# A change to a kernel

A Trainium2 kernel in raw Bass. Each change is traced through the code before it is run; then its result is given, and at the end why.

## The inputs

From the reference program:

~~~python
kernel_name = 'mk_gnn_resnorm_d4_gnn_r16_839b92'
~~~

The reference program's inputs, by name, type and shape:

~~~text
x: float32 [6250, 256]
src: int32 [106250]
dst: int32 [106250]
edge_weight: float32 [106250]
L0_gnn_w_self: float32 [256, 256]
L0_gnn_w_neigh: float32 [256, 256]
L1_gnn_W1: float32 [3, 256, 256]
L1_gnn_b1: float32 [3, 256]
L1_gnn_W2: float32 [3, 256, 256]
L1_gnn_b2: float32 [3, 256]
L1_gnn_eps: float32 [3]
L1_gnn_gamma: float32 [3, 256]
L1_gnn_beta: float32 [3, 256]
L2_gnn_W_gc: float32 [256, 256]
L2_gnn_b_gc: float32 [256]
L2_gnn_W_res: float32 [256, 256]
L2_gnn_b_res: float32 [256]
L2_gnn_Wg: float32 [256, 64]
L2_gnn_bg: float32 [64]
L2_gnn_w1: float32 [64, 256, 512]
L2_gnn_b1: float32 [64, 512]
L2_gnn_w2: float32 [64, 512, 256]
L2_gnn_b2: float32 [64, 256]
L2_gnn_gamma: float32 [256]
L2_gnn_beta: float32 [256]
L3_gnn_weight: float32 [256, 256]
L3_gnn_learnable_diag: float32 [256]
L3_gnn_bias: float32 [256]
~~~

## The kernel

This version passes the check below. Parts that the changes do not touch are left out, as marked.

~~~python
import itertools
import concourse.bass as bass
from concourse import mybir
from contextlib import ExitStack
N = 6250
E = 106250
D = 256
P = 128
NT = -(-N // P)
LAST = N - (NT - 1) * P
NPAD = NT * P
QT = 4
NQ = -(-NT // QT)
QW = QT * D
# ... lines 15 to 24 left out
PASSES = 6
# ... lines 26 to 29 left out
HID = 512
CAP = 1024
MB = 4
MC = -(-((2 * N + (P - 1) * NE) // P) // MB) * MB
# ... lines 34 to 37 left out
def general(nc, ctx, a, out, PS):
    f32, i32, u32, bf16 = mybir.dt.float32, mybir.dt.int32, mybir.dt.uint32, mybir.dt.bfloat16
    ALU, ACT, AX = mybir.AluOpType, mybir.ActivationFunctionType, mybir.AxisListType
    DS = bass.DynSlice
# ... lines 42 to 44 left out
    def sem(name):
        s = ctx.enter_context(nc.semaphore(f"general_{name}"))
        numbers.append(s.num)
        return s
# ... lines 49 to 55 left out
    X = sb("X", NT * D)
    Hb = sb("Hb", NT * D)
    ACC = sb("ACC", NT * D)
    ring = sb("ring", 4 * QW)
    pick = sb("pick", 2 * QW)
    REC = sb("REC", NCH * 4)
    TTS = [sb(f"TT{b}", NCH, i32) for b in range(2)]
    WA = sb("WA", 2 * 2 * D)
    VEC = sb("VEC", 4 * D)
# ... lines 65 to 91 left out
    ET = TTS[0][:, 0:MC]
    def bank(b, w=512, off=0):
        return PS[:, b * 512 + off:b * 512 + off + w]
    Z = ring[:, 0:2 * QW]
# ... lines 96 to 100 left out
    s_lot = [sem(f"record_lot{j}_loaded") for j in range(2)]
# ... lines 102 to 114 left out
    s_dve = sem("vector_steps")
# ... lines 116 to 159 left out
    s_wl = [sem(f"expert_weights{j}_loaded") for j in range(MB)]
    s_xl = [sem(f"expert_rows{j}_loaded") for j in range(MB)]
# ... lines 162 to 166 left out
    s_yc = sem("expert_outputs_copied")
# ... lines 168 to 193 left out
    GW = NT * NE
    LOG, OH1, OH2, MM = (Hb[:, n * GW:(n + 1) * GW] for n in range(4))
    W1B = [Hb[:, j * 2048:j * 2048 + 1024] for j in range(MB)]
    W2B = [Hb[:, j * 2048 + 1024:j * 2048 + 2048] for j in range(MB)]
    HT = [Hb[:, 8192 + j * 512:8704 + j * 512] for j in range(MB)]
    B1T0 = 10240
    B1T = Hb[:, B1T0:B1T0 + 256]
    B2B = [Hb[:, 10496 + j * 256:10752 + j * 256] for j in range(MB)]
    XSB, XTB, YB = ([ring[:, (m * MB + j) * 256:(m * MB + j + 1) * 256] for j in range(MB)] for m in range(3))
# ... lines 203 to 208 left out
    def wait(e, s, value):
        e.wait_ge(s, value)
        if not isinstance(value, int):
            e.sem_inc(s_idle, 1)
    class Steps:
        def __init__(self, e, s):
            self.e, self.s, self.at, self.n, self.alone = e, s, 0, 0, False
        def link(self, ins):
            ins.then_inc(self.s, 1)
            self.at = self.at + 1
            self.n += 1
            wait(self.e, self.s, self.at) if self.alone else self.e.wait_ge(self.s, self.at)
            self.alone = False
# ... lines 222 to 235 left out
        last = NT - (NQ - 1) * QT
# ... lines 237 to 256 left out
    def load_values(e, row, c, w, most):
        return nc.values_load_multi_w_load_instructions(
            row[0:1, c:c + w] if fixed(c) else row[0:1, DS(c, w)], engines=(e.engine,), min_val=0, max_val=most,
            skip_runtime_bounds_check_because="the row's numbers are clamped where it is made")[1]
# ... lines 261 to 278 left out
    w1_rows = a["L2_gnn_w1"].rearrange("e d h -> (e d) h")
    w2_rows = a["L2_gnn_w2"].rearrange("e h d -> (e h) d")
    SQ = VEC[:, 0:D]
# ... lines 282 to 301 left out
    def expert_products(pe):
        mm = nc.tensor.matmul
# ... lines 304 to 325 left out
        def hidden(g, j, c):
            pe.wait_ge(s_xt, c + 1)
            pe.wait_ge(s_wl[j], g * 48 + 48)
# ... lines 329 to 335 left out
        def output(j, c):
            pe.wait_ge(s_g, c + 1)
            if not (fixed(c) and c == 0):
                pe.wait_ge(s_yc, c)
            for m in range(4):
                mm(bank(1, D), HT[j][:, m * P:(m + 1) * P], W2B[j][:, m * D:(m + 1) * D], start=m == 0, stop=False)
            mm(bank(1, D), ones[0:1, :], B2B[j][0:1, :], start=False, stop=True).then_inc(s_y, 1)
# ... lines 343 to 361 left out
    def expert_scalar(act, S, normalise):
        fn = nc.scalar.activation
# ... lines 364 to 370 left out
        fn(B1T, bank(2, 4 * NE), ACT.Copy).then_inc(s_b1c, 1)
        act.wait_ge(s_b1c, 1)
        for g, j, c in chunks(act):
            if j == 0:
                experts = load_values(act, ET, c, MB, NE - 1)
            wait(act, s_h, c + 1)
            if not (fixed(c) and c < MB):
                wait(act, s_y, c - (MB - 1))
# ... lines 379 to 382 left out
        for q, nt, _ in groups(act):
            wait(act, s_cen, q + 1)
            if not (fixed(q) and q == 0):
                wait(act, s_bnm, q + 1)
            fn(Z[:, 0:nt * D], part(ACC, q, nt), ACT.Square).then_inc(s_csq, 1)
# ... lines 388 to 391 left out
    def expert_vector(dve, V, statistics):
# ... lines 393 to 422 left out
        v.tensor_scalar(nchb[0:NE, :], ones[0:NE, :], col[0:NE, 1:2], float(P), ALU.mult, ALU.mult).then_inc(s_route, 1)
# ... lines 424 to 455 left out
        for g, j, c in chunks(dve):
# ... lines 457 to 461 left out
            v.tensor_copy(YB[j], bank(1, D)).then_inc(s_yc, 1)
# ... lines 463 to 477 left out
        v.tensor_scalar(VEC[:, 2 * D:3 * D], bank(1, D), 1.0 / N, LN_EPS, ALU.mult, ALU.add).then_inc(s_bns, 1)
# ... lines 479 to 490 left out
    def general_sp(sp):
# ... lines 492 to 527 left out
        sp.dma_start(X[0:LAST, (NT - 1) * D:NT * D], a["x"][(NT - 1) * P:N, :]).then_inc(s_x, 16)
# ... lines 529 to 536 left out
        def store_rows(k):
            for q, nt, _ in groups(sp):
                src = Z[:, QW:QW + nt * D] if k == 3 else part(Hb if k in (1, 2) else X, q, nt)
                sp.wait_ge(s_fin, q + NQ * k + 1)
                if k == PASSES - 1 and fixed(q) and q == NQ - 1:
                    sp.dma_start(out[(NT - 1) * P:N, :], src[0:LAST, :]).then_inc(s_out, 16)
# ... lines 543 to 546 left out
        for k in range(4):
            store_rows(k)
            weights(k + 1)
            if k == 0:
                sp.wait_ge(s_pos[1], 1)
                sp.dma_start(pend, Hb[:, 8 * EW:12 * EW]).then_inc(s_pend, 16)
            if k == 1:
                xz = xs_dram[0:MC * P, :].rearrange("(p r) d -> p r d", p=P)
                for r in range(0, MC, NT):
                    w = min(NT, MC - r)
                    sp.dma_start(xz[:, r:r + w, :], VEC[:, 3 * D:4 * D].unsqueeze(1).broadcast_to((P, w, D))).then_inc(s_zero, 16)
# ... lines 558 to 560 left out
        def store_outputs(j, c):
            rows = ys_dram[c * P:(c + 1) * P, :] if fixed(c) else ys_dram[DS(c * P, P), :]
            sp.dma_start(rows, YB[j]).then_inc(s_ys[j], 16)
        for g, j, c in chunks(sp):
# ... lines 565 to 569 left out
            sp.dma_start(XSB[j], xs_dram[c * P:(c + 1) * P, :] if fixed(c) else xs_dram[DS(c * P, P), :]).then_inc(s_xl[j], 16)
            if not (fixed(g) and g == 0):
                sp.wait_ge(s_yc, c - (MB - 1))
                store_outputs(j, c - MB)
            sp.dma_start(W1B[j].rearrange("p (k n) -> p k n", k=2),
                         w1_rows[DS(e * D, D), :].rearrange("(k p) n -> p k n", p=P)).then_inc(s_wl[j], 16)
            sp.dma_start(W2B[j].rearrange("p (k n) -> p k n", k=4),
                         w2_rows[DS(e * HID, HID), :].rearrange("(k p) n -> p k n", p=P)).then_inc(s_wl[j], 16)
            sp.dma_start(B2B[j][0:1, :], a["L2_gnn_b2"][DS(e, 1), :]).then_inc(s_wl[j], 16)
        for j in range(MB):
            sp.wait_ge(s_yc, MC - MB + j + 1)
# ... lines 581 to 593 left out
    def general_pool(pool):
# ... lines 595 to 613 left out
        def scatter_half(i, h):
            wait(pool, s_staged, i * 2 + h + 1)
# ... lines 616 to 623 left out
        def lot_round(k, i):
            r = i * 2 + sum(LOTS[:k])
            for b in range(2):
                if not (fixed(r) and r == 0):
                    wait(pool, s_win[b], (i + sum(LOTS[:k]) // 2) * (16 * ROUND))
                src = pend[:, (r + b) * W:(r + b + 1) * W] if fixed(r) else pend[:, DS((r + b) * W, W)]
                pool.dma_start(LOT[:, b * W:(b + 1) * W], src).then_inc(s_lot[b], 16)
            for b in range(2):
                wait(pool, s_lot[b], (i + sum(LOTS[:k]) // 2) * 16 + 16)
# ... lines 633 to 641 left out
        def gather_half(k, i, h, first):
            n = i * 2 + NH * k + h
            wait(pool, s_stage, n + 1)
            if not (first and k == 0):
                wait(pool, s_prod, n - 1)
# ... lines 647 to 650 left out
        def prepare(k, q, nt):
            if not (fixed(q) and q == 0):
                wait(pool, s_t, q + NQ * k)
# ... lines 654 to 670 left out
        for k in range(PASSES):
            if k == 5:
                expert_moves(pool, lot_rounds)
            if k:
                wait(pool, s_tab, 16 * NQ * k)
# ... lines 676 to 694 left out
        mm = nc.tensor.matmul
# ... lines 696 to 817 left out
    def general_act(act):
        S = Steps(act, s_act)
        fn = nc.scalar.activation
        def stage_scatter(i, h):
            if not (fixed(i) and i == 0):
                wait(act, s_scat[h], i * (16 * HALF))
# ... lines 824 to 826 left out
            fn(STG[:, h * HALF * 4:(h + 1) * HALF * 4], src, ACT.Copy).then_inc(s_staged, 1)
# ... lines 828 to 838 left out
        def stage_gather(k, i, h, first):
            if not (first and k == 0):
                wait(act, s_prod, i * 2 + NH * k + h - 1)
            c = i * ROUND + h * HALF
            src = RECV[:, c:c + HALF, 0] if fixed(c) else RECV[:, DS(c, HALF), 0]
            fn(IDX[:, h * HALF:(h + 1) * HALF], src, ACT.Copy).then_inc(s_stage, 1)
# ... lines 845 to 854 left out
        def normalise(key, q, nt, dst, second=0):
# ... lines 856 to 858 left out
            wait(act, s_rs, n)
# ... lines 860 to 895 left out
        def late(k, q, nt):
            if k in (0, 5):
                normalise(k, q, nt, part(X, q, nt)).then_inc(s_fin, 1)
            elif k < 4:
                normalise(k, q, nt, U).then_inc(s_ln, 1)
                if k == 3:
                    S.link(normalise(3, q, nt, part(X, q, nt), 1))
                    if not (fixed(q) and q == 0):
                        wait(act, s_tab, q * 16 + 16 * NQ * 3)
# ... lines 905 to 931 left out
    def general_dve(dve):
        V = Steps(dve, s_dve)
# ... lines 934 to 966 left out
        def chunk_tiles(V, b):
# ... lines 968 to 973 left out
            v.tensor_scalar(nchb[0:NT, :], ones[0:NT, :], col[0:NT, 1:2], float(P), ALU.mult, ALU.mult).then_inc(s_cnt[b], 1)
# ... lines 975 to 984 left out
        def slots(V, b, hi):
# ... lines 986 to 1041 left out
        def add_half(k, i, h, more=True):
# ... lines 1043 to 1046 left out
            for j, t in enumerate(at_tile):
# ... lines 1048 to 1052 left out
                v.tensor_tensor(ACC[:, DS(t, D)], ACC[:, DS(t, D)], PS[:, slot * D:(slot + 1) * D], ALU.add).then_inc(s_acc, 1)
# ... lines 1054 to 1081 left out
        def consume(k, q, nt):
            dve.wait_ge(s_mm, q + NQ * k + 1)
            if k == 4:
# ... lines 1085 to 1087 left out
                v.tensor_copy(at(Hb, q * (QT * NE), nt * NE), bank(6, nt * NE)).then_inc(s_lgc, 1)
# ... lines 1089 to 1105 left out
            if k in (1, 2, 3):
# ... lines 1107 to 1110 left out
                if k < 3:
                    v.tensor_scalar(part(Hb, q, nt), U[:, 0:nt * D], 0.0, None, ALU.max).then_inc(s_fin, 1)
# ... lines 1113 to 1167 left out
WT = 18
# ... lines 1169 to 1173 left out
GC = 3
GT = WT // GC
SLOTS = 9
MORE = 3
RING = (SLOTS + MORE) // GC
# ... lines 1179 to 1181 left out
DENSE = [t for t in range(NT - 2) if t * STORED // (NT - 2) != (t + 1) * STORED // (NT - 2)]
ND = len(DENSE)
DENSE_PASSES = (1, 2, 3, 4)
WEIGHTED = {0: DENSE[1:16:2], 5: sorted(DENSE[1::2] + DENSE[6:7])}
SPARSE = [[t for t in range(NT) if t not in (DENSE if k in DENSE_PASSES else WEIGHTED[k])] for k in range(PASSES)]
GROUPS = [GT * len(SPARSE[k]) for k in range(PASSES)]
GBASE = [sum(GROUPS[:k]) for k in range(PASSES + 1)]
DSTEPS = GT * (len(SPARSE[1]) - 2)
# ... lines 1190 to 1192 left out
BINNED = [(0, t) for t in DENSE] + [(1 if j < SORTED1 else 3, t) for j, t in enumerate(SPARSE[1])]
BIN_AT = [APART * i for i in range(ND)] + [3 + 11 * (i % SORTED1) for i in range(NT - ND)]
BUILT = [(0, t) for t in DENSE] + [(5, t) for t in WEIGHTED[5]]
PACE = GT * (NT - len(WEIGHTED[5])) // len(WEIGHTED[5]) - 1
# ... lines 1197 to 1208 left out
assert len(HEAD_AT) == HEAD
AW = max(b - a for a, b in zip(QB, QB[1:])) * P // 4
XB = sorted({b for a, e in zip(QB, QB[1:]) for b in (a, (a + e + 1) // 2)} | {NT})
XN = len(XB) - 1
XA = 3
XW = max(b - a for a, b in zip(XB, XB[1:])) * P
RP = 2 * D
HST = RP + 2
# ... lines 1217 to 1220 left out
RBG = -(-NT // 3)
BIN = 64
# ... lines 1223 to 1234 stand in the diff
def widened_at(k, e):
    i, x = divmod(e, XN)
# ... lines 1237 to 1243 left out
def _sequence(k):
    ends = [(GT * j + GT - 1, q, "sparse", j) for j, q in enumerate(SPARSE[k])]
    for i, q in enumerate(DENSE if k in DENSE_PASSES else WEIGHTED[k]):
# ... lines 1247 to 1250 left out
        if k in DENSE_PASSES:
            taken = {e for e, *_ in ends}
            last = next(e for e in itertools.count(last) if e % GT in (1, 3) and e not in taken)
        else:
            last += (2 - last) % GT
        ends.append((last, q, "dense" if k in DENSE_PASSES else "weighted", i))
    assert len({e for e, *_ in ends}) == NT
# ... lines 1258 to 1268 left out
    _p = len(RANKED) - 1
    RANKED.append(min(RANKED[-1] + 3, IN_ORDER[min(_p, NT) - 1] if _p else 0))
# ... lines 1271 to 1277 stand in the diff
    for _r in range(RBG):
        _stored = max(SEQ[_k - 1][PLACE[_k - 1][t]][0] for t in range(3 * _r, min(3 * _r + 3, NT))) + OFFSETS[_k - 1]["S"]
# ... lines 1280 to 1288 left out
assert NHG * HCH == NCH
ONES_AT = {4 + 2 * h: h for h in range(NHG)}
COUNT_AT = {g + 1: h for g, h in ONES_AT.items()}
assert max(COUNT_AT) < GROUPS[2]
# ... lines 1293 to 1299 left out
def gnn(nc, a, out):
# ... lines 1301 to 1303 left out
    DS = bass.DynSlice
    ctx = ExitStack()
    with ctx:
# ... lines 1307 to 1315 left out
        def sem(name):
            return fast.enter_context(nc.semaphore(name))
# ... lines 1318 to 1322 left out
        b5_dram = dram("bins_by_source", (P, 2 * NT * BC))
# ... lines 1324 to 1326 left out
        ys_dram = dram("expert_outputs", (MCR * P, D))
        a_dram = dram("dense_blocks", (ND, P, NT * P), u8)
        x2_dram = dram("second_outputs", (NPAD, D))
        base = -(-nc.sbuf_base // 32) * 32
        HH = sb("HH", 3 * NT * D)
        ACC, Hb, X = (HH[:, n * NT * D:(n + 1) * NT * D] for n in range(3))
        ring = sb("ring", 4 * QW)
        pick = sb("pick", 2 * QW + 64)
        more = sb("more", RING * GC * (HST + P) - 4 * QW - 2 * QW - 64)
        def rounded(name, at, cols):
            return nc.alloc_sbuf_tensor_at(name, [P, cols], f32r, offset=base + 4 * at)
        WIDE_AT = -(-PL // 8) * 8
        BB = -(-(WIDE_AT + XA * XW) // 8) * 8
        PLANES = rounded("plane_rows", 0, PL)
        WIDE = rounded("wide_blocks", WIDE_AT, XA * XW)
# ... lines 1342 to 1349 stand in the diff
        TU = sb("TU", 2 * D)
        HN = sb("HN", HNB * RP)
        HS = sb("HS", 2 * D)
# ... lines 1353 to 1375 left out
        IM = sb("IM", NE)
        lanei = sb("lanei", 1)
        trib = sb("trib", P, bf16)
# ... lines 1379 to 1384 stand in the diff
        assert MC + 2 * MCR + NE <= 2 * D
        nchb, trii, onesl, real = TM1[:, 0:P], TM1[:, P:2 * P], TZ[:, 0:P], tri[:, LAST:LAST + 1]
        s_const = sem("constants_made")
# ... lines 1388 to 1393 left out
        s_r = [sem(f"tile_edges{j}_loaded") for j in range(4)]
# ... lines 1395 to 1402 left out
        s_raw = [sem(f"bins_of_tile{j}_loaded") for j in range(2)]
# ... lines 1404 to 1406 left out
        s_cmp = sem("tiles_compacted")
        s_dve = sem("vector_steps")
# ... lines 1409 to 1420 left out
        s_xr = [sem(f"first_outputs{j}_loaded") for j in range(3)]
# ... lines 1422 to 1424 left out
        s_al = [sem(f"dense_part{j}_loaded") for j in range(QA)]
        s_ax = sem("dense_parts_widened")
        s_dq = sem("dense_parts_done")
        s_rl = [sem(f"plane_rows{j}_loaded") for j in range(3)]
# ... lines 1429 to 1432 left out
        s_hs = [sem(f"own_rows{j}_loaded") for j in range(2)]
        s_acc = [sem(f"second_outputs{j}_loaded") for j in range(len(ACC_PARTS) - 1)]
# ... lines 1435 to 1462 left out
        s_rk = sem("rank_products_done")
        s_pr = sem("tiles_routed")
# ... lines 1465 to 1471 stand in the diff
        s_here_w = sem("experts_whose_weights_are_here")
        s_w1 = sem("first_weights_copied")
# ... lines 1474 to 1476 left out
        s_yc = sem("expert_outputs_copied_and_one")
# ... lines 1478 to 1490 left out
        def bank(b, w=512, off=0):
            return PS[:, b * 512 + off:b * 512 + off + w]
# ... lines 1493 to 1502 left out
        AB = [HH[:, AB_AT + j * AW:AB_AT + (j + 1) * AW].bitcast(u8) for j in range(QA)]
        FE = [HH[:, AB_AT - (j + 1) * D:AB_AT - j * D] for j in range(2)]
        XR = [HH[:, AB_AT - (j + 3) * D:AB_AT - (j + 2) * D] for j in range(3)]
# ... lines 1506 to 1509 left out
        def ecols(n, dt=f32):
            v = HH[:, HB + n * EW:HB + (n + 1) * EW]
            return v.bitcast(dt) if dt != f32 else v
        HB = BB + 2 * NT * BC + 8 * WT + 3 * WT + 5 * WT // 2 + 2 * NT * (WT + 1) + 2 * NT + WT * BC * 5 // 2 + 8 * BC
        SRCI, OHI = ecols(0, i32), ecols(2, i32)
        SHI, SLO = ecols(1), ecols(0)
        assert HB + 3 * EW <= AB_AT
        spot, limit = [0], [PL]
        def scratch(cols, dt=f32):
            v = HH[:, spot[0]:spot[0] + cols]
# ... lines 1520 to 1551 left out
        OHC = OHCU[:, WT * P // 2:WT * P // 2 + WT * BC // 2].bitcast(bf16).rearrange("p (k c) -> p k c", k=WT)
# ... lines 1553 to 1557 left out
        MVFR = scratch(WT * BC * 5 // 2)
        MVF = MVFR.bitcast(bf16).rearrange("p (k f c) -> p k f c", f=5, c=BC)
        RANKS = MVFR[:, 0:WT * NT].rearrange("p (k s) -> p k s", k=WT)
        BINS = [scratch(4 * BC).rearrange("p (f c) -> p f c", f=4) for _ in range(2)]
        S0 = BB
        ENDS = HH[:, S0 + NCH * 4:S0 + NCH * 4 + 8].bitcast(i32)
        ENDH = HH[:, S0 + NCH * 4 + 8:S0 + NCH * 4 + 16]
        GE = HH[:, S0 + NCH * 4 + 16:S0 + NCH * 4 + 16 + ENDB * NT].rearrange("p (b t) -> p b t", b=ENDB)
        PADW = 173
        PADT = [HH[:, S0 + NCH * 4 + 512 + n * PADW:S0 + NCH * 4 + 512 + (n + 1) * PADW].bitcast(i32) for n in range(2)]
        GROW = HH[:, S0 + NCH * 4 + 1024:S0 + NCH * 4 + 1024 + P].bitcast(i32)
        GLT = HH[:, S0 + NCH * 4 + 1024 + P:S0 + NCH * 4 + 1024 + 2 * P]
        RIDX = HH[:, S0 + NCH * 4 + 1536:S0 + NCH * 4 + 1537].bitcast(u32)
        LIM = HH[:, S0 + NCH * 4 + 1537:S0 + NCH * 4 + 1538]
        SLOT = ring[:, 0:SLOTS * RS].rearrange("p (j d) -> p j d", d=RS)
        def slot_row(k, slot, lo, w):
            if k in DENSE_PASSES:
                return SLOTR[:, slot * HST + lo:slot * HST + lo + w]
            return SLOT[:, slot, lo:lo + w] if slot < SLOTS else more[:, (slot - SLOTS) * D + lo:(slot - SLOTS) * D + lo + w]
        def slot_pick(k, slot):
# ... lines 1578 to 1580 left out
            return pick[:, slot * P:(slot + 1) * P] if slot < SLOTS else more[:, at_more:at_more + P]
        CEN = [ring[:, 8 * D + j * D:9 * D + j * D] for j in range(4)]
        CSQ = [pick[:, j * D:(j + 1) * D] for j in range(4)]
        BROW = [pick[:, QW + j * D:QW + (j + 1) * D] for j in range(2)]
        BU = [ring[:, j * QW:(j + 1) * QW] for j in range(2)]
        BST, BMV, BSM = ([ring[:, 8 * D + j * 64 + lo:8 * D + j * 64 + lo + w] for j in range(2)] for lo, w in ((0, 24), (24, 8), (32, 16)))
        GW = NT * NE
# ... lines 1588 to 1592 left out
        RANKI, LANEI = (scratch(2 * NT, i32) for _ in range(2))
        LT, TOP, OFFB = scratch(NE), scratch(NE), scratch(NE // 2, bf16)
        RMUL = scratch(3 * 2 * NE)
# ... lines 1596 to 1611 stand in the diff
        CMV = HN[:, 0:3 * BC * WT].bitcast(bf16).rearrange("p (k f c) -> p k f c", f=6, c=WT)
        spot[0] = 0
        def packing(cols, dt=f32):
# ... lines 1615 to 1617 left out
        COC = packing(BC * WT // 2, bf16).rearrange("p (k c) -> p k c", c=WT)
        FLD = packing(3 * BC, bf16).rearrange("p (f k) -> p f k", f=6)
        LANE, COLUMN = packing(BC // 2, bf16), packing(BC // 2, bf16)
        PI = [packing(BC, i32) for _ in range(4)]
        POWN, PAT, PREST = (packing(BC) for _ in range(3))
        assert spot[0] <= NCH
        OWN5 = HH[:, BB + 2 * NT * BC + NCH:BB + 2 * NT * BC + NCH + NT * BC]
        RT = ring[:, GW:GW + 4 * NT]
        IDXC = ring[:, GW + 8 * NT:GW + 8 * NT + P].bitcast(u32)
        GI = ring[:, GW + 6 * NT:GW + 8 * NT].bitcast(u32)
        SQ = VEC[:, 0:D]
        def wait(e, s, value):
            e.wait_ge(s, value)
            if not isinstance(value, int):
                e.sem_inc(s_idle, 1)
        class Steps:
            def __init__(self, e, s):
                self.e, self.s, self.at, self.n, self.alone = e, s, 0, 0, False
            def link(self, ins):
                ins.then_inc(self.s, 1)
                self.at = self.at + 1
                self.n += 1
                wait(self.e, self.s, self.at) if self.alone else self.e.wait_ge(self.s, self.at)
                self.alone = False
            def loop(self, start, end, per):
# ... lines 1643 to 1646 left out
                assert self.n - n == per, (self.n - n, per)
# ... lines 1648 to 1650 left out
        def chunks(e):
            for c in range(MCR):
# ... lines 1653 to 1655 left out
        def at(buf, c, w=1):
            return buf[:, c:c + w] if fixed(c) else buf[:, DS(c, w)]
        def load_values(e, row, c, w, most):
            return nc.values_load_multi_w_load_instructions(
                row[0:1, c:c + w] if fixed(c) else row[0:1, DS(c, w)], engines=(e.engine,), min_val=0, max_val=most,
                skip_runtime_bounds_check_because="the row's numbers are clamped where it is made")[1]
        def bounded(e, row, c, w, most):
            return [e.value_load(row[0:1, n:n + 1], min_val=1, max_val=most) for n in range(c, c + w)]
# ... lines 1664 to 1784 left out
        w1_rows = a["L2_gnn_w1"].rearrange("e d h -> (e d) h")
        w2_rows = a["L2_gnn_w2"].rearrange("e h d -> (e h) d")
# ... lines 1787 to 1800 left out
        def _(sp):
# ... lines 1802 to 1845 left out
            for d0 in range(0, NT, 7):
                starts = load_values(sp, STI, d0, 7, FLEN - CAPT)
                for d in range(d0, d0 + 7):
                    if d >= 4:
                        sp.wait_ge(s_r[d % 4], 16 * (d // 4))
                    sp.dma_start(R[:, d], frows[:, DS(starts[d - d0], CAPT)].rearrange("f (p j) -> p f j", p=P)).then_inc(s_r[d % 4], 16)
                if d0 == 0:
                    sp.dma_start(tiles(X0[:, 0:(NT - 1) * D], NT - 1),
                                 a["x"][0:(NT - 1) * P, :].rearrange("(t p) d -> p t d", p=P)).then_inc(s_x, 16)
                    sp.dma_start(X0[0:LAST, (NT - 1) * D:NT * D], a["x"][(NT - 1) * P:N, :]).then_inc(s_x, 16)
# ... lines 1856 to 1858 left out
            def store_row(k, p):
# ... lines 1860 to 1868 left out
                sp.dma_start(out[q * P:q * P + n, :], tile(Hb, q)[0:n, :]).then_inc(s_out, 16)
# ... lines 1870 to 1917 left out
            for k in range(5):
# ... lines 1919 to 1928 left out
                for g in range(STEPS[k]):
# ... lines 1930 to 1941 left out
                    for name, p in events(k, g):
                        if name == "O" and k == 4:
# ... lines 1944 to 1946 left out
                        if name == "F" and k == 4:
                            store_row(k, p)
                        if name == "N" and k == 3:
# ... lines 1950 to 1960 left out
            sp.dma_start(B1R, a["L2_gnn_b1"]).then_inc(s_b1, 16)
            def load_bins(to, t, j):
# ... lines 1963 to 1983 stand in the diff
                    sp.dma_start(B5L, b5_dram).then_inc(s_b5l, 16)
                if e in (10, 20, 30, 40):
                    lo, hi = NT * (e - 10) // 40, NT * e // 40
                    sp.wait_ge(s_route, 4)
                    sp.dma_start(tiles(X[:, lo * D:hi * D], hi - lo),
                                 feats_dram[lo * P:hi * P, :].rearrange("(t p) d -> p t d", p=P)).then_inc(s_xf, 16)
            for e in (NE - 2, NE - 1):
# ... lines 1991 to 1999 stand in the diff
            sp.dma_start(VEC[:, 0:D], a["L2_gnn_gamma"].partition_broadcast(P)).then_inc(s_bnv, 16)
            sp.dma_start(VEC[:, D:2 * D], a["L2_gnn_beta"].partition_broadcast(P)).then_inc(s_bnv, 16)
# ... lines 2002 to 2006 left out
            for g in range(STEPS[5]):
# ... lines 2008 to 2013 left out
                for name, p in events(5, g):
                    if name == "N":
# ... lines 2016 to 2027 left out
        def _(pool):
            imprecise = dict(allow_small_or_imprecise_dtypes=True)
# ... lines 2030 to 2071 left out
            pool.wait_ge(s_idx, 1)
            for c in range(MCR):
                if c >= MB:
                    pool.wait_ge(s_et, c - (MB - 1))
                pool.indirect_dma_start(XSB[c % MB], None, x2_dram,
                                        bass.IndirectOffsetOnAxis(ap=IDXC[:, c:c + 1], axis=0)).then_inc(s_xl[c % MB], 16)
            pool.wait_ge(s_route, 4)
            for j in range(MB):
                pool.wait_ge(s_ys[j], 16 * (MCR // MB))
# ... lines 2081 to 2086 left out
            pool.wait_ge(s_cmp, len(SPARSE[5]))
# ... lines 2088 to 2098 left out
        def _(pe):
# ... lines 2100 to 2296 left out
            def one_pass(k):
                for g in range(STEPS[k]):
# ... lines 2299 to 2315 left out
                    for name, p in events(k, g):
# ... lines 2317 to 2324 left out
                        if name == "G":
# ... lines 2326 to 2342 left out
            for n in range(2 * NT):
# ... lines 2344 to 2346 left out
                mm(bank(1, P), OHHI[:, n * P:(n + 1) * P], c, start=n == 0, stop=n == 2 * NT - 1, skip_group_check=True).then_inc(s_inv, 1)
# ... lines 2348 to 2358 left out
            def expert_hidden(j, c):
                pe.wait_ge(s_xt, c + 1)
                pe.wait_ge(s_w1, c + 1)
                if not (fixed(c) and c < MB):
                    pe.wait_ge(s_g, c - (MB - 1))
                for m in range(4):
                    for b in range(2):
                        last = mm(bank(3 + j, P, m * P), W1S[c % 2][:, b * HID + m * P:b * HID + (m + 1) * P],
                                  XTB[j][:, b * P:(b + 1) * P], start=b == 0, stop=b == 1)
                last.then_inc(s_h, 1)
            def expert_output(j, c, w):
                pe.wait_ge(s_g, c + 1)
# ... lines 2371 to 2377 stand in the diff
                    pe.wait_ge(s_cp, 2 * i + 2)
                    if i:
                        pe.wait_ge(s_cmp, i)
                    for k in range(BC):
                        last = mm(bank(7, 2 * CW, 64), COL[:, k, :], CMV[:, k, :, :], start=k == 0, stop=k == BC - 1)
                    last.then_inc(s_cpp, 1)
            expert_transposes(0, 0, 0)
# ... lines 2385 to 2391 stand in the diff
                if not (fixed(c) and c == 0):
                    expert_output((j + MB - 1) % MB, c - 1, before)
                before = slots[j]
                for i, n in compaction(c):
                    compact(i, n)
            expert_output((MCR - 1) % MB, MCR - 1, before)
# ... lines 2398 to 2426 left out
        def _(act):
# ... lines 2428 to 2430 left out
            for m in range(2):
                last = fn(WA[:, m * 512:(m + 1) * 512], bank(3 + m), ACT.Copy)
# ... lines 2433 to 2443 left out
            def operand(p):
# ... lines 2445 to 2449 left out
                fn(TZ[:, :], sums, ACT.Copy).then_inc(s_z, 1)
            def copy_transposes(k, q):
# ... lines 2452 to 2458 left out
                fn(TZT[:, 0:w], bank(2, w), ACT.Copy).then_inc(s_zt, 1)
# ... lines 2460 to 2481 left out
            def gate_copy(p):
# ... lines 2483 to 2485 left out
                fn(TM1[:, :], bank(3, D), ACT.Copy).then_inc(s_gatec, 1)
            def block_copies(u, n):
                for pos in places(n - 12, APART) if BUILT[u][0] == 0 else ():
# ... lines 2489 to 2494 left out
                    fn(AST[u % 2][:, m * 512:m * 512 + w], bank(5 + f % 2, w), ACT.Copy).then_inc(s_be, 1)
                for pos in weighted_places(u, n - 2) if weighted(u) is not None else ():
# ... lines 2497 to 2501 left out
                    fn(AW32[f % OWN][:, 0:w], bank(weighted_bank(u, pos), w), ACT.Copy).then_inc(s_bwe, 1)
            def keep_bins(b):
# ... lines 2504 to 2513 left out
                fn(B5[:, :, t, BC - 1:BC], new[:, :, BC - 1:BC], ACT.Copy).then_inc(s_bin, 1)
# ... lines 2515 to 2552 left out
            def widen(k, e):
# ... lines 2554 to 2562 left out
                fn(WIDE[:, e % XA * XW:e % XA * XW + w], AB[n % QA][:, lo:lo + w], ACT.Copy).then_inc(s_ax, 1)
            def one_pass(k):
                for g in range(STEPS[k]):
# ... lines 2566 to 2577 left out
                    for name, p in events(k, g):
                        if name == "Z" and k == 0:
                            operand(p)
                        if name == "T":
# ... lines 2582 to 2586 left out
                        if name in ("Q", "Q2"):
                            root(k, p, name == "Q2")
                        if name == "N":
                            normalise(k, p)
                        if name == "GT":
# ... lines 2592 to 2602 left out
            fn(B1T, bank(2, 4 * NE), ACT.Copy).then_inc(s_b1c, 1)
            act.wait_ge(s_b1c, 1)
            def expert_copy_in(j, c):
# ... lines 2606 to 2608 left out
                fn(XTB[j], bank(0, D), ACT.Copy).then_inc(s_xt, 1)
            def store_outputs(c):
                act.wait_ge(s_yc, c + 2)
# ... lines 2612 to 2621 stand in the diff
            first_weights(0)
            first_weights(1)
            expert_copy_in(0, 0)
            for g, j, c in chunks(act):
                if c < MCR - 1:
                    expert_copy_in((j + 1) % MB, c + 1)
                wait(act, s_h, c + 1)
                if not (fixed(c) and c < MB):
                    wait(act, s_y, c - (MB - 1))
                e = needs[c] - 1
                for m in range(4):
                    last = fn(HT[j][:, m * P:(m + 1) * P], bank(3 + j, P, m * P), ACT.Gelu, bias=Hb[:, DS(e + (B1T0 + m * NE), 1)])
                last.then_inc(s_g, 1)
                if (c + 2) % MB == 0 and c + 2 < MCR:
                    chunk_values(c + 2)
                if c + 2 < MCR:
# ... lines 2638 to 2640 left out
            for c in range(MCR - 3, MCR):
# ... lines 2642 to 2668 left out
        def _(dve):
# ... lines 2670 to 2679 left out
            v.tensor_tensor(GE, iota[:, 0:NT].unsqueeze(1).broadcast_to((P, ENDB, NT)),
                            ENDH[:, 0:ENDB].unsqueeze(2).broadcast_to((P, ENDB, NT)), ALU.is_gt).then_inc(s_setup, 1)
# ... lines 2682 to 2711 left out
            def sort_into_bins(b, n):
# ... lines 2713 to 2768 left out
                if n == 7:
# ... lines 2770 to 2772 left out
                    v.tensor_tensor(MVF, OHC.unsqueeze(2).broadcast_to((P, WT, 5, BC)),
                                    FLDP.rearrange("p f k -> p k f").unsqueeze(3).broadcast_to((P, WT, 5, BC)), ALU.mult).then_inc(s_bd, 1)
# ... lines 2775 to 2792 left out
            def block_build(u, n):
                of, t = BUILT[u]
                v_ = weighted(u)
                if of == 5 and n == 2:
# ... lines 2797 to 2808 left out
                    v.tensor_copy(bins[:, 3, :], raw[:, BC:2 * BC]).then_inc(s_un, 1)
# ... lines 2810 to 2831 left out
            def compact(i, n):
# ... lines 2833 to 2863 left out
                if n == 2:
# ... lines 2865 to 2867 left out
                    v.tensor_tensor(CMV, COC.unsqueeze(2).broadcast_to((P, BC, 6, WT)),
                                    FLD.rearrange("p f k -> p k f").unsqueeze(3).broadcast_to((P, BC, 6, WT)), ALU.mult).then_inc(s_cp, 1)
                if n == 5:
# ... lines 2871 to 2878 left out
                    v.scalar_tensor_tensor(IDX5[:, c], PREST[:, 0:WT], float(P), moved(0), ALU.mult, ALU.add).then_inc(s_cmp, 1)
# ... lines 2880 to 2885 left out
            def one_hot(g):
# ... lines 2887 to 2892 left out
                v.tensor_tensor(OHH, LANES1[:, 0:NT].unsqueeze(1).broadcast_to((P, HCH, NT)),
                                SHIP.unsqueeze(2).broadcast_to((P, HCH, NT)), ALU.is_equal).then_inc(s_oh, 1)
# ... lines 2895 to 3115 left out
            def block_constants():
                v.tensor_scalar(iota1[:, 0:P], iota[:, :], 1.0, None, ALU.add)
                V.link(v.tensor_scalar(iota1[:, P:2 * P], iota[:, :], float(P + 1), None, ALU.add))
                v.tensor_copy(iota1b, iota1)
                V.link(v.memset(UP, 0.0))
                v.memset(UP[BIN:P, 0:1], float(P))
                V.link(v.memset(UP[0:BIN, 1:2], float(P)))
# ... lines 3123 to 3135 left out
            v.tensor_copy(onesl, real.broadcast_to((P, P)))
            v.tensor_copy(CNT[:, 0:NE], earlier(NT)).then_inc(s_route, 1)
            dve.wait_ge(s_rk, 1)
            V.link(v.tensor_scalar(coli[0:NE, 0:1], bank(7, 1)[0:NE, :], float(CAP), float(P - 1), ALU.min, ALU.add))
# ... lines 3140 to 3142 left out
            v.tensor_scalar(OKAY, RANK, float(CAP), None, ALU.is_lt)
# ... lines 3144 to 3149 left out
            v.tensor_scalar(pick[0:NE, P:MC], iota[0:NE, 0:MC - P], float(P), col[0:NE, 2:3], ALU.add, ALU.is_ge).then_inc(s_gap, 1)
# ... lines 3151 to 3153 left out
            for s in range(2):
                last = v.tensor_tensor(g3(LOOK[s]), g3(OHS[s]), OFFB.unsqueeze(1).broadcast_to((P, NT, NE)), ALU.mult)
# ... lines 3156 to 3159 left out
            V.link(v.tensor_tensor(SELC, SELC, RANKI, ALU.add))
            V.link(v.scalar_tensor_tensor(CHUNK, SELC, 1.0, OKAY, ALU.add, ALU.mult))
            V.link(v.tensor_scalar(CHUNK, CHUNK, -1.0, None, ALU.add))
# ... lines 3163 to 3169 stand in the diff
            V.link(v.tensor_scalar(col[0:1, 5:6], bank(7, 1, 256 + MCR)[0:1, :], float(NE), None, ALU.not_equal))
            V.link(v.tensor_tensor(col[0:1, 6:7], col[0:1, 6:7], col[0:1, 5:6], ALU.add))
            v.tensor_scalar(FLAG[0:1, :], col[0:1, 6:7], 1.0, None, ALU.min).then_inc(s_flag, 1)
            v.scalar_tensor_tensor(SELC, SELC, float(P), LANE5, ALU.mult, ALU.add).then_inc(s_route, 1)
            lane_one_hots(lanes_at(STEPS[4]))
            for n in range(2 * NT):
                if n >= OHN:
                    dve.wait_ge(s_inv, n - OHN + 1)
                v.tensor_scalar(OHC5[:, n % OHN * P:(n % OHN + 1) * P], iotab, CHUNK[:, n:n + 1], None, ALU.is_equal).then_inc(s_ohc, 1)
            dve.wait_ge(s_inv, 2 * NT)
            V.link(v.tensor_copy(SQ[:, 0:P], bank(0, P)))
            v.scalar_tensor_tensor(IDXC, bank(1, P), float(P), SQ[:, 0:P], ALU.mult, ALU.add).then_inc(s_idx, 1)
            dve.wait_ge(s_exp, 1)
            V.link(v.tensor_scalar(G12[:, 0:NT], RT[:, 0:NT], 1.0, None, ALU.add))
            V.link(v.reciprocal(G12[:, 0:NT], G12[:, 0:NT]))
            V.link(v.tensor_tensor(G12[:, NT:2 * NT], G12[:, 0:NT], RT[:, 0:NT], ALU.mult))
            dve.wait_ge(s_route, 3)
            for s in range(2):
                c = slice(s * NT, (s + 1) * NT)
                v.tensor_tensor(G12[:, c], G12[:, c], pairs(OKAY)[:, :, s], ALU.mult)
                last = v.scalar_tensor_tensor(GI[:, c], pairs(SELC)[:, :, s], float(MCR * P - 1), pairs(OKAY)[:, :, s], ALU.min, ALU.mult)
            last.then_inc(s_route, 1)
            dve.wait_ge(s_prod, group(5, 0))
            dve.wait_ge(s_b1t, 1)
            v.tensor_copy(COLUMNS, iota[:, :])
            v.tensor_scalar(LANES, iota[:, :], 1.0, None, ALU.add).then_inc(s_yc, 1)
# ... lines 3196 to 3208 stand in the diff
                    dve.wait_ge(s_acc[ACC_PARTS.index(t)], 16)
                dve.wait_ge(s_slot[n % 8], combine_count(n))
                if n:
                    dve.wait_ge(s_cu, n)
                v.scalar_tensor_tensor(tile(ACC, t), ring[:, n % 8 * D:(n % 8 + 1) * D], G12[:, s * NT + t:s * NT + t + 1], tile(ACC, t),
# ... lines 3214 to 3225 left out
            V.link(v.tensor_scalar(mean, bank(0, D), 1.0 / N, None, ALU.mult))
            V.link(v.tensor_tensor(square, mean, mean, ALU.mult))
            V.link(v.scalar_tensor_tensor(square, bank(1, D), 1.0 / N, square, ALU.mult, ALU.subtract))
# ... lines 3229 to 3264 left out
            dve.wait_ge(s_cmp, len(SPARSE[5]))
# ... lines 3266 to 3295 left out
~~~

## The check

Each version is built for the chip and then run in the instruction-level simulator with its race detector on. The run must end, and the outputs must be finite and agree with the reference within bounds. A version can fail by a data race, a semaphore race, a deadlock, NaN or inf, wrong values, a read of memory that it has not written, or a refusal by the build. The simulator fills memory that was never written with NaN and refuses most reads of bytes that still belong to an earlier tile.

## Change 1, to the kernel above

~~~diff
--- before.py
+++ after.py
@@ -1223,12 +1223,13 @@
 BC = 26
 STOREB = 21
 MCR = 120
+WBUF = 8
 PACK_AT = [1 + 25 * i // 8 for i in range(len(SPARSE[5]))]
 LASTB = {0: 26, 5: 7 + PACE}
 OFFSETS = [dict(Z=1, T=2, L=3, A=4, F=5, Q=6, F2=7, N=8, R=9, S=10)] + \
     [dict(O=-1, Z=1, T=2, H=3, L=4, F=5, Q=6, F2=7, R=8, S=9)] * 2 + \
     [dict(O=-1, Z=1, T=2, H=3, L=4, X=4, F=5, Q=6, F2=7, Q2=8, F3=9, N=9, R=10, S=11)] + \
-    [dict(O=-1, Z=1, T=2, L=3, F=4, GT=5, G=6, LG=7), dict(Z=1, T=2, L=3, F=4, Q=5, F2=6, N=7)]
+    [dict(O=-1, Z=1, T=2, L=4, F=5, GT=6, G=8, LG=9), dict(Z=1, T=2, L=3, F=4, Q=5, F2=6, N=7)]
 STEPS = [GROUPS[k] + max(9, *OFFSETS[k].values()) for k in range(PASSES)]
 def dense_step(b):
     return (b - HEAD) * DSTEPS // (ND * NT - HEAD) if b >= HEAD else -1
@@ -1271,7 +1272,7 @@
 ROUNDS = len(RANKED) - 1
 OHN = 24
 PAIRS = 6
-ACC_PARTS = [0, 7, 21, NT]
+ACC_PARTS = [0, 7, 16, NT]
 REBUILD = [{} for _ in range(PASSES + 1)]
 for _k in range(1, 5):
     _at = 0
@@ -1342,8 +1343,10 @@
         SLOTR = rounded("slot_rows", 3 * NT * D, RING * GC * HST)
         PICKR = rounded("slot_picks", 3 * NT * D + RING * GC * HST, RING * GC * P)
         REC = sb("REC", NCH * 4)
+        wv_at = -(-nc.sbuf_base // 32) * 32
         WA = sb("WA", 2 * 2 * D)
         VEC = sb("VEC", 4 * D)
+        assert nc.sbuf_base == wv_at + 4 * WBUF * D
         TZ = sb("TZ", D)
         TZT = sb("TZT", 2 * D)
         TM1 = sb("TM1", D)
@@ -1379,6 +1382,7 @@
         onesb = sb("onesb", P, bf16)
         G12 = sb("G12", 2 * NT)
         ET = TZT[:, 0:MC].bitcast(i32)
+        WV = nc.alloc_sbuf_tensor_at("expert_second_biases", [P, WBUF * D], f32, offset=wv_at)
         SLOTW, SLOTB = (TZT[:, MC + n * MCR:MC + (n + 1) * MCR].bitcast(i32) for n in range(2))
         DONE_AT = TZT[:, MC + 2 * MCR:MC + 2 * MCR + NE].bitcast(i32)
         NEED = TZ[:, P:P + MCR].bitcast(i32)
@@ -1465,7 +1469,7 @@
         s_ohc = sem("chunk_one_hots_built")
         s_inv = sem("rows_of_chunks_summed")
         s_idx = sem("rows_of_chunks_made")
-        s_wl = [sem(f"expert_weights{j}_loaded") for j in range(MB)]
+        s_wl = [sem(f"expert_weights{j}_loaded") for j in range(WBUF)]
         s_xl = [pool_sem(f"expert_rows{j}_gathered") for j in range(MB)]
         s_et = sem("expert_inputs_transposed")
         s_xt = sem("expert_transposes_copied")
@@ -1596,16 +1600,17 @@
         OHLO, OHHI = (HH[:, n * NT * P:(n + 1) * NT * P].bitcast(bf16) for n in range(2))
         OHC5 = pick[:, 512:512 + OHN * P // 2].bitcast(bf16)
         LOOK = [Hb[:, n * GW // 2:(n + 1) * GW // 2].bitcast(bf16) for n in range(2)]
-        W1B = [Hb[:, j * 2048:j * 2048 + 1024] for j in range(MB)]
-        W2B = [Hb[:, j * 2048 + 1024:j * 2048 + 2048] for j in range(MB)]
+        W_AT = NT * D - 4 * 2048
+        W1B, W2B = ([HH[:, W_AT + j * 2048 + h * 1024:W_AT + j * 2048 + (h + 1) * 1024] for j in range(WBUF)] for h in range(2))
+        assert ACC_PARTS[2] * D <= W_AT
         HT = [Hb[:, 8192 + j * 512:8704 + j * 512] for j in range(MB)]
         W1S = [Hb[:, 10496 + j * 1024:10496 + (j + 1) * 1024] for j in range(2)]
         B1T0 = 10240
         B1T = Hb[:, B1T0:B1T0 + 256]
-        B2B = [more[:, j * 256:(j + 1) * 256] for j in range(MB)]
+        B2B = [WV[:, j * D:(j + 1) * D] for j in range(WBUF)]
         XSB, XTB, YB = ([ring[:, (m * MB + j) * 256:(m * MB + j + 1) * 256] for j in range(MB)] for m in range(3))
         B1R = pick[0:NE, 0:HID]
-        B5L = HH[:, 21 * D:21 * D + 2 * NT * BC]
+        B5L = HH[:, 0:2 * NT * BC]
         CRAW = B5L.rearrange("p (f s c) -> p f s c", f=2, s=NT)
         COL = pick[:, 0:BC * P // 2].bitcast(bf16).rearrange("p (k m) -> p k m", k=BC)
         LANES, COLUMNS = (pick[:, (BC + j) * P // 2:(BC + j + 1) * P // 2].bitcast(bf16) for j in range(2))
@@ -1963,21 +1968,23 @@
                 sp.dma_start(to.rearrange("p (f c) -> p f c", f=2),
                              b5_dram.rearrange("p (f s c) -> p f s c", f=2, s=NT)[:, :, t, :]).then_inc(s_raw[j], 16)
             def weights_here(e):
-                sp.wait_ge(s_wl[e % MB], 48 * (e // MB + 1))
+                sp.wait_ge(s_wl[e % WBUF], 48 * (e // WBUF + 1))
                 sp.sem_inc(s_here_w, 1)
             for e in range(NE):
-                j = e % MB
-                if e >= MB and j == 0:
-                    finished = bounded(sp, DONE_AT, e - MB + 1, MB, MCR + 1)
+                j = (e + WBUF // 2) % WBUF
+                if e >= WBUF and e % MB == 0:
+                    finished = bounded(sp, DONE_AT, e - WBUF + 1, MB, MCR + 1)
                 if e >= 2:
                     weights_here(e - 2)
-                if e >= MB:
-                    wait(sp, s_yc, finished[j])
+                if e == 4:
+                    sp.wait_ge(s_inv, 2 * NT)
+                if e >= WBUF:
+                    wait(sp, s_yc, finished[e % MB])
                 sp.dma_start(W1B[j].rearrange("p (k n) -> p k n", k=2),
-                             w1_rows[e * D:(e + 1) * D, :].rearrange("(k p) n -> p k n", p=P)).then_inc(s_wl[j], 16)
+                             w1_rows[e * D:(e + 1) * D, :].rearrange("(k p) n -> p k n", p=P)).then_inc(s_wl[e % WBUF], 16)
                 sp.dma_start(W2B[j].rearrange("p (k n) -> p k n", k=4),
-                             w2_rows[e * HID:(e + 1) * HID, :].rearrange("(k p) n -> p k n", p=P)).then_inc(s_wl[j], 16)
-                sp.dma_start(B2B[j], a["L2_gnn_b2"][e:e + 1, :].broadcast_to((P, D))).then_inc(s_wl[j], 16)
+                             w2_rows[e * HID:(e + 1) * HID, :].rearrange("(k p) n -> p k n", p=P)).then_inc(s_wl[e % WBUF], 16)
+                sp.dma_start(B2B[j], a["L2_gnn_b2"][e:e + 1, :].broadcast_to((P, D))).then_inc(s_wl[e % WBUF], 16)
                 if e == 0:
                     sp.wait_ge(s_b5, 16)
                     sp.wait_ge(s_inv, 2 * NT)
@@ -1991,9 +1998,10 @@
                 weights_here(e)
             for j in range(HNB):
                 sp.wait_ge(s_hn[j], rows_stored(j, 5 * NT))
+            sp.wait_ge(s_cmp, len(SPARSE[5]))
             for j, (lo, hi) in enumerate(zip(ACC_PARTS, ACC_PARTS[1:])):
                 if hi == NT:
-                    sp.wait_ge(s_cmp, len(SPARSE[5]))
+                    sp.wait_ge(s_yc, MCR + 1)
                 sp.dma_start(tiles(ACC[:, lo * D:hi * D], hi - lo),
                              x2_dram[lo * P:hi * P, :].rearrange("(t p) d -> p t d", p=P)).then_inc(s_acc[j], 16)
             sp.wait_ge(s_u, nth(5, 0))
@@ -2371,7 +2379,7 @@
                 if c >= 2:
                     pe.wait_ge(s_yc, c)
                 for m in range(4):
-                    last = mm(bank(1 + c % 2, D), HT[j][:, m * P:(m + 1) * P], Hb[:, DS(w + (2 * HID + m * D), D)], start=m == 0, stop=m == 3)
+                    last = mm(bank(1 + c % 2, D), HT[j][:, m * P:(m + 1) * P], HH[:, DS(w + (W_AT + 2 * HID + m * D), D)], start=m == 0, stop=m == 3)
                 last.then_inc(s_y, 1)
             def compact(i, n):
                 if n == 4:
@@ -2385,7 +2393,7 @@
             pe.wait_ge(s_route, 3)
             for g, j, c in chunks(pe):
                 if j == 0:
-                    slots = load_values(pe, SLOTW, c, MB, (MB - 1) * 4 * HID)
+                    slots = load_values(pe, SLOTW, c, MB, (WBUF - 1) * 4 * HID)
                 if c < MCR - 1:
                     expert_transposes(g + (j == MB - 1), (j + 1) % MB, c + 1)
                 expert_hidden(j, c)
@@ -2612,10 +2620,10 @@
                 act.dma_start(ys_dram[c * P:(c + 1) * P, :], YB[c % MB]).then_inc(s_ys[c % MB], 16)
             def first_weights(c):
                 wait(act, s_here_w, needs[c])
-                fn(W1S[c % 2], Hb[:, DS(slots[c], 2 * HID)], ACT.Copy).then_inc(s_w1, 1)
+                fn(W1S[c % 2], HH[:, DS(slots[c] + W_AT, 2 * HID)], ACT.Copy).then_inc(s_w1, 1)
             def chunk_values(c):
                 needs.update(zip(range(c, c + MB), bounded(act, NEED, c, MB, NE)))
-                slots.update(zip(range(c, c + MB), load_values(act, SLOTW, c, MB, (MB - 1) * 4 * HID)))
+                slots.update(zip(range(c, c + MB), load_values(act, SLOTW, c, MB, (WBUF - 1) * 4 * HID)))
             needs, slots = {}, {}
             act.wait_ge(s_route, 3)
             chunk_values(0)
@@ -3163,7 +3171,8 @@
             dve.wait_ge(s_rk, 3)
             V.link(v.tensor_scalar(ET[0:1, :], bank(7, MC, 256)[0:1, :], float(NE - 1), None, ALU.min))
             V.link(v.tensor_scalar(DONE_AT[0:1, :], bank(7, NE, 64)[0:1, :], float(MCR), 1.0, ALU.min, ALU.add))
-            V.link(v.tensor_scalar(SLOTB[0:1, :], ET[0:1, 0:MCR], MB - 1, None, ALU.bitwise_and))
+            V.link(v.tensor_scalar(SLOTB[0:1, :], ET[0:1, 0:MCR], 0.0, float(WBUF // 2), ALU.add, ALU.add))
+            V.link(v.tensor_scalar(SLOTB[0:1, :], SLOTB[0:1, :], WBUF - 1, None, ALU.bitwise_and))
             v.tensor_scalar(NEED[0:1, :], ET[0:1, 0:MCR], 1.0, None, ALU.add)
             v.tensor_scalar(SLOTW[0:1, :], SLOTB[0:1, :], float(4 * HID), None, ALU.mult)
             V.link(v.tensor_scalar(SLOTB[0:1, :], SLOTB[0:1, :], float(D), None, ALU.mult))
@@ -3196,13 +3205,13 @@
             dve.wait_ge(s_yc, 1)
             for g, j, c in chunks(dve):
                 if j == 0:
-                    slots = load_values(dve, SLOTB, c, MB, (MB - 1) * D)
+                    slots = load_values(dve, SLOTB, c, MB, (WBUF - 1) * D)
                 for i, n in compaction(c):
                     compact(i, n)
                 dve.wait_ge(s_y, c + 1)
                 if g:
                     dve.wait_ge(s_ys[j], g * 16)
-                v.tensor_tensor(YB[j], bank(1 + c % 2, D), more[:, DS(slots[j], D)], ALU.add).then_inc(s_yc, 1)
+                v.tensor_tensor(YB[j], bank(1 + c % 2, D), WV[:, DS(slots[j], D)], ALU.add).then_inc(s_yc, 1)
             for n in range(2 * NT):
                 t, s = n // 2, n % 2
                 if s == 0 and t in ACC_PARTS:
~~~

### Trace

1. Hunks in order.
- `WBUF = 8`. Pass 4 offsets L, F, GT, G and LG move to 4, 5, 6, 8 and 9.
- `ACC_PARTS` middle bound goes from 21 to 16.
- `wv_at` and an assert are placed around `WA` and `VEC`.
- `WV` is a `[P, 2048]` f32 view at `wv_at`.
- `s_wl` becomes 8 semaphores.
- `W1B`/`W2B` become 8 slots of `HH` from `W_AT`; `B2B` moves from `more` to `WV`; `B5L` moves to `HH[:, 0:...]`.
- SP weight loop: new slot rule, an `s_inv` wait at e == 4, and `finished` from e = 8.
- SP ACC reload: `s_cmp` is waited first, and `s_yc` before the last part.
- PE, ACT and DVE read `HH` and `WV` at new bases. `SLOTB` gains an add before the `bitwise_and`.

2. Sizes. N = 6250 gives NT = 49, and NT*D = 12544. `ACC` is HH[0:12544], `Hb` is HH[12544:25088], `X` is the rest. `W_AT` = 12544 - 8192 = 4352. Slot j starts at 4352 + 2048j, so slot 4 starts at 12544, which is Hb column 0. Slots 4 to 7 are Hb[0:8192], the old home; slots 0 to 3 are ACC[4352:12544]. The assert needs 16*256 = 4096 <= 4352, which holds. Slots 4 to 7 stop below `HT` at Hb 8192.

3. Does the slot index agree across engines? SP uses `j = (e + WBUF // 2) % WBUF`: e=0 gives 4, e=3 gives 7, e=4 gives 0, e=8 gives 4. DVE makes (ET + 4) & 7 in `SLOTB`, through an integer view, then multiplies by 2048 or 256. These match. The largest value is 7*2048 = 14336; PE's furthest end is 14336 + 4352 + 1024 + 768 + 256 = 20736, which equals `W_AT` + 8*2048. In bounds.

4. Do the load counts hold? `s_wl[e % WBUF]` receives three increments of 16 per use; e=0 waits 48, e=8 waits 96. `finished` at e=8 reads `DONE_AT[1:5]` and e=8 uses element 0, DONE_AT[1], where the chunks of expert 0 end. That is the previous owner of slot 4. Correct for e=9 to 11 too, and in later groups of four.

5. Are the ACC slots free when e = 4 to 7 load? `OHLO` and `OHHI` cover n*6272 to (n+1)*6272, all of ACC, and PE reads them until `s_inv` reaches 98. SP already waits `s_inv` in the e == 0 branch, and again at e == 4. `RANKI`, `OKAY` and `SELC` coexist with those one-hots, so they are not expected in ACC; their exact place is left out. `B5L` is now HH[0:2548], below 4352, loaded after the e == 0 wait. The buffers behind `packing` are left out.

6. Is the ACC reload safe? `s_cmp` now precedes part 0, which covers columns 0 to 1792, and part 1, 1792 to 4096; both could hit `B5L`. Part 2 starts at 4096 and waits `s_yc` 121, which is 1 + 120 chunks, so every weight read through PE is finished. `s_acc` has three members for three parts. Closed.

7. `WV` is the delicate alias. `WA` has 2*2*256 = 1024 columns and `VEC` has 4*256 = 1024; together 2048, so the assert holds without padding. WV slots 0 to 3 are `WA`, slots 4 to 7 are `VEC`. Slot 4 is columns 1024 to 1280, that is VEC[:, 0:256].

8. Who else uses VEC[:, 0:256] in this phase? The line `SQ = VEC[:, 0:D]` inside `gnn` gives it a second name. DVE, unchanged, runs:
`dve.wait_ge(s_inv, 2 * NT)`
`V.link(v.tensor_copy(SQ[:, 0:P], bank(0, P)))`
`v.scalar_tensor_tensor(IDXC, bank(1, P), float(P), SQ[:, 0:P], ...)`.
So DVE writes VEC[:, 0:128] after `s_inv` reaches 98, then reads it to make the gather indices.

9. Question: is the e=0 bias DMA ordered against that? On SP at e = 0: j = 4, no `finished` wait, no `weights_here`, no e == 4 wait. The three DMAs go out, the third being `sp.dma_start(B2B[j], ...)` with `B2B[4]` = WV[:, 1024:1280] = `SQ`. Only afterwards comes `if e == 0:` with `sp.wait_ge(s_b5, 16)` and `sp.wait_ge(s_inv, 2 * NT)`. The wait sits behind the DMA, so it does not hold it back.

10. Does DVE wait for the DMA instead? Before the copy it waits `s_inv`, which counts PE's one-hot products and not a load of weights. Its printed waits include no `s_wl` and no `s_here_w`. The DMA's completion goes to `s_wl[0]`, waited only by SP at e = 2. Nothing printed orders the DMA's write of VEC[:, 0:256] with DVE's write and read of VEC[:, 0:128]. The DMA page of the Trainium skill names the completion semaphore as the ordering a DMA offers, and DVE does not wait on it.

11. Could SP be held before its loop past the making of `IDXC`? Lines 1950 to 1960 are partly left out. If SP were already behind `s_idx`, the later `s_inv` wait at e == 0 would do nothing; that wait stands there because the `B5L` load needs it, with the weights issued ahead. The old `B2B` was in `more`, so this overlap is new.

12. Consequences in each order. If the DMA lands first, DVE overwrites columns 0 to 127 of expert 0's bias with lane sums, and every chunk of expert 0 adds them in `YB`: wrong values. If the DMA lands between the copy and the read, `IDXC` is built from biases. Only the DMA landing after both is harmless. The overlap itself is reported before any of these shows in an output.

13. Remaining places. WV slots 0 to 3 overwrite `WA` from e = 4; whether pass 5's weights sit there, or are loaded again, is left out, so a second fault is possible. `VEC` gets gamma and beta after the last `weights_here`, and those DMAs follow the ACC reload, which waits `s_yc` 121, so the bias reads are done. The shifted pass 4 offsets keep max(9, 9) = 9, so `STEPS` is unchanged; the events that use them are mostly left out. The two new `SLOTB` steps are linked, so they are ordered.

14. Weighing. Slot arithmetic, counts and the ACC region close on printed lines. The e=0 bias load into `VEC[:, 0:D]` against DVE's `SQ` copy is ordered by no printed wait on either side. Wrong values would follow in some orders, but the race detector should meet the unordered pair first. The forecast is a data race.

Verdict before the run: it fails with a data race (chance of passing: 8 in 100).

### Result

The version failed with a data race.

~~~text
RaceCondition: Single-core race (core 0)
WRITE(VEC) without proper synchronization with prior op WRITE(expert_second_biases_53) that updates expert_weights0_loaded to 48, but this WRITE only waited on expert_weights0_loaded >= 0. The prior op is SDMA packets on HWDGE queue of SP (qSPDynamicHW) engines 0,1,2,3,4,5,6,7,8,9,10,11,12,13,14,15 (#1241 on engine 0).
Prior Instruction I-3068 :  SP DMACopy out=[dt.float32@expert_second_biases_53_set+1024:[[2048, 128], [1, 256]]] in=[dt.float32@in_L2_gnn_b2_set:[[0, 128], [1, 256]]] queue=qSPDynamicHW mode=Copy oob_is_err=True cce_op=AluOpType.bypass single_packet=False ant_dge_precooked=True  update:S[expert_weights0_loaded]+=16
Current Instruction I-90321 : DVE TensorCopy wait:S[rows_of_chunks_summed]>=98 out=[dt.float32@VEC_set:[[1024, 128], [1, 128]]] in=[dt.float32@PS_set:[[4096, 128], [1, 128]]]  update:S[vector_steps]++1
~~~

## Trying a fix

Steps 9 and 10 found this. The DMA I-3068 fills columns 1024 to 1280 of `expert_second_biases_53`, which are VEC columns 0 to 256. I-90321 is `v.tensor_copy(SQ[:, 0:P], bank(0, P))`, with no wait on `expert_weights0_loaded`. The copy needs scratch outside `WV`; the bytes of `IDXC`, written next, serve.

~~~diff
--- before.py
+++ after.py
@@ -3187,6 +3187,7 @@
                 v.tensor_scalar(OHC5[:, n % OHN * P:(n % OHN + 1) * P], iotab, CHUNK[:, n:n + 1], None, ALU.is_equal).then_inc(s_ohc, 1)
             dve.wait_ge(s_inv, 2 * NT)
-            V.link(v.tensor_copy(SQ[:, 0:P], bank(0, P)))
-            v.scalar_tensor_tensor(IDXC, bank(1, P), float(P), SQ[:, 0:P], ALU.mult, ALU.add).then_inc(s_idx, 1)
+            lane_sums = ring[:, GW + 8 * NT:GW + 8 * NT + P]
+            V.link(v.tensor_copy(lane_sums, bank(0, P)))
+            v.scalar_tensor_tensor(IDXC, bank(1, P), float(P), lane_sums, ALU.mult, ALU.add).then_inc(s_idx, 1)
             dve.wait_ge(s_exp, 1)
             V.link(v.tensor_scalar(G12[:, 0:NT], RT[:, 0:NT], 1.0, None, ALU.add))
~~~

The copy now writes the float32 view of the 128 columns that `IDXC` occupies, and the next instruction overwrites them element by element after the linked wait. Pool still waits `s_idx` before reading them, and no count or space changes. VEC is then untouched by this printed pair. The remaining risk is a hidden user of `WA` or the rest of `VEC`, such as weights of pass 5 loaded before the experts, which the first stop would have masked. Chance of passing: 66 in 100.

The patched version passed the check.

The run confirms that no other reported fault lay behind this one, including at the hidden users of `WA` and `VEC` that the forecast feared; the patched version was not run on a chip. The patch cures the fault. It adds no wait, and the early load of expert 0's bias and every line of change 1 stay. The printed code shows no other use of `SQ[:, 0:P]` to mend.

## Why change 1 failed

Two names over the same bytes need an order between two users when at least one of them writes, and the DMA page of the Trainium skill names the completion semaphore as what a DMA offers. Before change 1, `B2B` lay in `more`, apart from `SQ`, so the lines needed no such order. A chip could be harmed too: a bias that lands first is overwritten and later added into `YB`, and a landing between copy and read spoils `IDXC`.

The trace in hindsight. Steps 8 to 10 decided it, with the exact pair and columns the message names.

Step 10 has one false phrase: "waited only by SP at e = 2". `weights_here(8)` waits `s_wl[0]` again for 96, in the trip e = 10. DVE still shows no wait on it, so the finding stands.

Step 5 rested on a guess that `RANKI`, `OKAY` and `SELC` are "not expected in ACC". Step 11 rested partly on left-out lines about where SP stands, and the message bears out that nothing ordered the load after the copy. Its "partly left out" is inexact: lines 1950 to 1960 are left out whole.

Step 13 left open whether slots 0 to 3 over `WA` are a second fault. The patched version keeps that alias unchanged and passes the check, so the simulator reports no such fault. It keeps the moved `B5L` and the shifted offsets as well, though no run tested either alone.

To carry over. When a change lays a new DMA destination over existing buffers, list every other name of those bytes, such as `SQ` for `VEC`. Check that each use through them is ordered against the DMA, as it is when the use is finished before the DMA is issued, by a wait that the issuing engine makes first, or when the use waits on that DMA's own completion semaphore or on something ordered after such a wait. Order alone does not suffice where the later use writes bytes whose loaded values are still needed: had DVE waited for the bias to land, its copy would still have destroyed 128 columns of it. Such a use needs other bytes, or must come before the load.
